# A change to a kernel

A Trainium2 kernel in raw Bass. Each change is traced through the code before it is run; then its result is given, and at the end why.

## The inputs

The reference program's inputs, by name, type and shape:

~~~text
x: float32 [1250, 1024]
src: int32 [21250]
dst: int32 [21250]
edge_type_8: int32 [21250]
L0_gnn_weight: float32 [8, 1024, 1024]
L0_gnn_root: float32 [1024, 1024]
L0_gnn_bias: float32 [1024]
L0_gnn_w_gate: float32 [2048, 1024]
L0_gnn_b_gate: float32 [1024]
L0_ffn_gate_w: float32 [8, 1024]
L0_ffn_w1: float32 [8, 1024, 256]
L0_ffn_w2: float32 [8, 256, 1024]
L0_ffn_w3: float32 [8, 1024, 256]
~~~

## The kernel

This version passes the check below. Parts that the changes do not touch are left out, as marked.

~~~python
import numpy as np
import concourse.bass as bass
from concourse import mybir
from contextlib import ExitStack
F32 = mybir.dt.float32
F32R = mybir.dt.float32r
BF16 = mybir.dt.bfloat16
I32 = mybir.dt.int32
U32 = mybir.dt.uint32
ALU = mybir.AluOpType
ACT = mybir.ActivationFunctionType
AX = mybir.AxisListType
P = 128
# ... lines 14 to 16 left out
def shapes(x, src, weight, w1, gate_w):
# ... lines 18 to 20 left out
    s["R"] = weight.shape[0]
    s["X"], _, s["H"] = w1.shape
    s["NT"] = -(-s["N"] // P)
    s["NP"] = s["NT"] * P
    s["KC"] = s["D"] // P
# ... lines 26 to 35 left out
def build_program(nc, x, src, dst, edge_type, weight, root, bias, w_gate, b_gate,
                  gate_w, w1, w2, w3, out):
    s = shapes(x, src, weight, w1, gate_w)
    N, D, R, X, H, NT, NP, KC, HC = (s[k] for k in ("N", "D", "R", "X", "H", "NT", "NP", "KC", "HC"))
    E, EFULL, EREST, ECOLS, ET, MT, MTE = (
        s[k] for k in ("E", "EFULL", "EREST", "ECOLS", "ET", "MT", "MTE"))
    LASTP = N - (NT - 1) * P
    HALF = D // 2
    assert ET % 4 == 0 and ECOLS >= EFULL + (EREST > 0) and HALF == BANK and D == 1024 and R == 8 and X == 8
    KEYS = NP * R
    BT = NT * R
    with ExitStack() as ctx:
        banks = ctx.enter_context(nc.psum_tensor("banks", [P, 8 * BANK], F32))
        psum = [banks[:, i * BANK:(i + 1) * BANK] for i in range(8)]
        def sem(name):
            return ctx.enter_context(nc.semaphore(name))
        size = {F32: 4, F32R: 4, BF16: 2, I32: 4, U32: 4}
        class Zone:
            def __init__(self, start, length):
                self.at, self.end, self.start = start, start + length, start
            def put(self, name, shape, dt):
                n = size[dt] * int(np.prod(shape[1:]))
                n = -(-n // 32) * 32
                assert self.at + n <= self.end, (name, self.at + n - self.end)
                t = nc.alloc_sbuf_tensor_at(name, shape, dt, offset=self.at)
                self.at += n
                return t
        KB = 1024
# ... lines 64 to 66 left out
        OFF_T = base + 185 * 32
        OFF_STAGE = OFF_T + 80 * KB
        OFF_YOUT = OFF_STAGE + 8 * KB
        OFF_W0 = OFF_YOUT + 8 * KB
        OFF_W1 = OFF_W0 + 32 * KB
        OFF_END = OFF_W1 + 32 * KB
# ... lines 73 to 79 left out
        tile_block = keep.put("tile_block", [P, ET], I32)
        tri = keep.put("tri", [P, P], BF16)
        ones = keep.put("ones", [P, P], BF16)
        acc = nc.alloc_sbuf_tensor_at("acc", [P, NT * D], F32, offset=OFF_END)
# ... lines 84 to 90 stand in the diff
        YX = dram("YX", (2, NP, D))
        INV = dram("INV", (KEYS, 1))
        SORTED = dram("SORTED", (P * (ET + 1), 3), I32)
        XN2 = dram("XN2", (NP, D))
# ... lines 95 to 99 left out
            def step(ins):
                count[0] += 1
                ins.then_inc(done, 1)
                eng.wait_ge(done, count[0])
            return step
        xhi = nc.alloc_sbuf_tensor_at("xhi", [P, KC, NP], F32R, offset=OFF_T)
        xlo = nc.alloc_sbuf_tensor_at("xlo", [P, KC, NP], F32R, offset=OFF_T + 4 * KC * NP)
# ... lines 107 to 114 left out
        before = z2t.put("before", [P, NT, ECOLS], F32)
# ... lines 116 to 130 left out
        x_first = nc.alloc_sbuf_tensor_at("x_first", [P, XA, D], F32, offset=OFF_W1)
# ... lines 132 to 138 left out
        xin = [sem(f"x_loaded{j}") for j in range(NT)]
# ... lines 140 to 148 left out
        stage = nc.alloc_sbuf_tensor_at("w_stage", [P, 2, 2, HALF], F32, offset=OFF_STAGE)
        w_early = nc.alloc_sbuf_tensor_at("w_early", [P, 2, 2, HALF], F32, offset=OFF_YOUT)
        yout = nc.alloc_sbuf_tensor_at("y_out", [P, 4, HALF], F32, offset=OFF_YOUT)
        whi = [nc.alloc_sbuf_tensor_at(f"whi{h}", [P, KC, HALF], F32R, offset=o)
               for h, o in enumerate((OFF_W0, OFF_W1))]
        wlo = [nc.alloc_sbuf_tensor_at(f"wlo{h}", [P, KC, HALF], F32R, offset=o + 16 * KB)
               for h, o in enumerate((OFF_W0, OFF_W1))]
        z2b = Zone(z2.at, LIMIT - z2.at)
        CPQ, SORT_R = 7, 2
        SG1 = ECOLS // (SORT_R * CPQ)
        assert SORT_R * SG1 * CPQ == ECOLS and SG1 % 2 == 0
# ... lines 160 to 166 stand in the diff
        z1 = Zone(OFF_END, LIMIT - OFF_END)
        s2hi = z1.put("s2hi", [P, KH, HN], F32R)
        s2lo = z1.put("s2lo", [P, KH, HN], F32R)
        s4hi = z1.put("s4hi", [P, KH, HN], F32R)
        s4lo = z1.put("s4lo", [P, KH, HN], F32R)
        half_v = [nc.alloc_sbuf_tensor_at(f"half_v{i}", [P, HALF], F32, offset=OFF_YOUT + 2 * KB * i) for i in range(4)]
        half_v.append(z1.put("half_v4", [P, HALF], F32))
        def summed_at(name, t):
# ... lines 175 to 181 stand in the diff
        half_u = [z1w.put(f"half_u{i}", [P, HALF], F32) for i in range(TR)]
        half_y = [z1w.put("half_y0", [P, HALF], F32),
# ... lines 184 to 198 stand in the diff
        CHAIN_A, ALONE, CHAIN_B, CHAIN_C = (0, 1, 2, 3, 4), (5, 6, 7, 0, 1), (2, 3, 4, 5, 6), (7, 0, 1, 2, 3)
        PRODUCT_BANKS = (CHAIN_A, CHAIN_A, ALONE, CHAIN_B, CHAIN_B, CHAIN_C, CHAIN_C)
        FIRST_HALF = R0 * 2 * NT
        def right(n, k):
            r, p = R0 + n // 7, n % 7
            w = TW[(r - R0) * D:(r - R0 + 1) * D, :] if p in (2, 3, 5, 6) else weight[r]
            low, wide = p in (1, 4, 5, 6), p in (3, 4, 5)
# ... lines 206 to 213 stand in the diff
        T_STEPS = 8 * (R - R0)
        t_stored = [16 + 64 * len(range(i, T_STEPS, TS)) for i in range(TS)]
        t_made, x21_moved = sem("t_weights_made"), sem("x21_moved")
        q_hi, q_lo, tile_done = sem("ring_hi_written"), sem("ring_lo_written"), sem("product_tiles_done")
        copied, summed = sem("product_tiles_copied"), sem("product_tiles_summed")
        s_raw, s_hi, s_ready = sem("x_sums_raw"), sem("x_sums_hi"), sem("x_sums_ready")
        OUTS = 48
        hy_out = [sem(f"half_y_stored{i}") for i in range(2)]
        YB, COUNT_BANK = 4, psum[7]
# ... lines 223 to 230 left out
        w_hi, w_lo = sem("w_hi_written"), sem("w_lo_written")
        y_ready, y_evac = sem("y_ready"), sem("y_evacuated")
        y_out = [sem(f"y_stored{i}") for i in range(YB)]
        cols_ready, cols_used, places_ready = (
            sem("onehots_ready"), sem("onehots_used"), sem("edge_places_ready"))
        acc_set, inv_ready, bias_in = (
            sem("acc_set"), sem("inv_ready"), sem("bias_loaded"))
        RANK_AFTER = ((0, NT - 1), (1, 3))
        FIRST_SPLITS, FIRST_LOADS = (3, 5, 7, 8), (4, 6, 8, 9)
        def w_rows(w, q, h):
            return w[2 * q * P:(2 * q + 2) * P, h * HALF:(h + 1) * HALF].rearrange("(k p) n -> p k n", p=P)
        z3 = Zone(OFF_W1 + 16 * KB, 16 * KB)
        after_acc = OFF_END + 4 * NT * D
        GR, HR, SR, SG = 6, 3, 4, 2
        gath_at = [OFF_W0 + 16 * KB + 4 * D * i for i in range(4)] + [z3.start, OFF_YOUT + 4 * KB]
        gath = [nc.alloc_sbuf_tensor_at(f"gathered{i}", [P, D], F32, offset=o) for i, o in enumerate(gath_at)]
        glo = [nc.alloc_sbuf_tensor_at(f"glo{i}", [P, D], F32R, offset=o) for i, o in enumerate(gath_at)]
# ... lines 248 to 250 left out
        LAG_SPLIT, LAG_OUT, LEAD = 3, 4, 2 * KC
# ... lines 252 to 255 left out
        g_in, G0 = pool_moved, [16 * n for n in pool_moves]
        assert GR == len(pool_moved)
        sel_ready, g_hi, g_lo, g_used, acc_done = (
            sem("sel_ready"), sem("rows_hi"), sem("rows_lo"), sem("edge_tiles_used"), sem("pairs_accumulated"))
        def steps():
            a, b = [(NT - 2, k) for k in range(KC)], [(NT - 1, k) for k in range(KC)]
            order = [(j, k) for j in range(NT - 2) for k in range(KC)] + a[:3]
            for k in range(3, KC):
                order += [b[k - 3], a[k]]
            order += b[KC - 3:]
            half, t, later = NT * KC, 0, {}
            for c in range(4 * half):
# ... lines 268 to 274 left out
                if k == KC - 1:
# ... lines 276 to 279 left out
        wghi = nc.alloc_sbuf_tensor_at("wghi", [P, KC, D], F32R, offset=OFF_T)
        wglo = nc.alloc_sbuf_tensor_at("wglo", [P, KC, D], F32R, offset=OFF_T + 32 * KB)
        za, zb, zc = (Zone(OFF_T + 64 * KB, 16 * KB), Zone(OFF_YOUT, OFF_W1 - OFF_YOUT),
# ... lines 283 to 286 left out
        zb.at += 8 * KB
# ... lines 288 to 406 left out
        def shift_logits(v, step, a, b):
            logits = LOGITS[:, a * X:b * X].rearrange("p (j e) -> p j e", e=X)
            step(v.tensor_reduce(red[:, 0, a:b], logits, AX.X, ALU.max))
            v.tensor_tensor(lg[:, a:b], logits, red[:, 0, a:b].unsqueeze(2).to_broadcast([P, b - a, X]),
                            ALU.subtract).then_inc(rt_lg, 1)
# ... lines 412 to 427 left out
        with nc.Block() as block:
            @block.sync
            def _(sp):
# ... lines 431 to 442 left out
                def load_x(*tiles):
                    for j in tiles:
                        if j == NT - 1:
                            sp.wait_ge(start_set, 1)
                        sp.dma_start(x_tile(j)[:rows(j)], x[j * P:j * P + rows(j), :]).then_inc(xin[j], 16)
# ... lines 448 to 456 left out
                def relation(r, first=False, last=False):
                    for h in range(2):
                        after = FIRST_LOADS if first and h == 0 else (0, 2, 4, 6)
                        for j in range(NT):
                            store(r, h, j)
                            if j in after:
                                q = after.index(j) + 2
                                r2, h2 = (r, h + 1) if q < 4 else (r, h + 2)
                                if h2 >= 2:
                                    r2, h2 = r2 + 1, h2 - 2
                                if not (last and r2 > r):
                                    load(r2, h2, q % 4)
                            if last and h == 0 and j == NT - 2:
                                sp.wait_ge(w_lo, R0 * 8)
                                for c in range(raw_n):
                                    load_raw(c)
                            if last and h == 1 and j < 8:
                                load_raw(raw_n + j)
                def load_raw(c):
# ... lines 476 to 478 left out
                    if c == 2 * KH:
                        for i in range(TS):
                            sp.wait_ge(t_moved[i], t_stored[i])
                    sp.dma_start(raw[:, c % raw_n], right(n, k)).then_inc(raw_in[c % raw_n], 16)
                def store_quarter(n, i):
                    s, p = n // 7, n % 7
                    at, done = (R0 + s) * NP + i * P, s * 5 * TR + i + 1
                    if p == 1:
                        sp.wait_ge(copied, (2 * s + 1) * TR + i + 1)
                        sp.dma_start(Y[at:at + P, 0:HALF], half_v[i][:]).then_inc(row_moved[i], 16)
                    if p == 4:
                        sp.wait_ge(summed, done + 2 * TR)
                        sp.dma_start(Y[at:at + P, HALF:D], half_y[i % 2][:]).then_inc(hy_out[i % 2], 16)
                    if p == 5:
                        sp.wait_ge(summed, done + 3 * TR)
                        sp.dma_start(Y[at + HN:at + HN + P, HALF:D], half_v[i][:]).then_inc(row_moved[i], 16)
                    if p == 6:
                        sp.wait_ge(summed, done + 4 * TR)
                        sp.dma_start(Y[at + HN:at + HN + P, 0:HALF], half_u[i][:]).then_inc(row_moved[i], 16)
                relation(0, first=True)
                sp.wait_ge(lo_done, 2 * NT)
                for a, part in enumerate((xhi, xlo)):
                    sp.dma_start(X21[a].rearrange("p (k n) -> p k n", n=HN),
                                 quarter(part, 1, 0).bitcast(F32)).then_inc(x21_moved, 16)
                for r in range(1, R0):
                    relation(r, last=(r == R0 - 1))
                for n in range(SN):
                    ahead = [c for c in range(KH * (n + 2) - 1, KH * (n + 3) - 1) if KH * 3 - 1 <= c < KH * SN]
                    for i in range(TR):
# ... lines 508 to 513 left out
                        if n == SN - 2 and i == 2:
                            sp.wait_ge(hy_out[0], 16 * 3 * (R - R0))
                            sp.wait_ge(hy_out[1], 16 * 2 * (R - R0))
                            sp.wait_ge(q_lo, KH * SN)
                            load(R0, 0, 0, True)
                            load(R0, 0, 1, True)
                def load3(g, q):
                    n = 4 * (g - 1) + q
                    if n < 2:
                        sp.wait_ge(w_lo, R0 * 8 + 4)
# ... lines 524 to 542 left out
                for g in range(4):
                    for j in range(NT):
# ... lines 545 to 564 left out
                        sp.dma_start(YX[g // 2, j * P:(j + 1) * P, (g % 2) * HALF:(g % 2 + 1) * HALF],
                                     yout[:, j % 2]).then_inc(y_out3[j % 2], 16)
                        if g == 0 and j < 2:
                            part = (xhi, xlo)[j]
                            sp.dma_start(quarter(part, 1, 0).bitcast(F32),
                                         X21[j].rearrange("p (k n) -> p k n", n=HN)).then_inc(x21_moved, 16)
# ... lines 571 to 601 left out
            def _(act):
# ... lines 603 to 633 left out
                split_hi(0, 0, 3, True)
                x_hi(1)
                root_of(2)
                root_of(3)
# ... lines 638 to 645 stand in the diff
                        beside_x = first and h == 0
                        after = FIRST_SPLITS if beside_x else (0, 2, 4, 6)
                        for j in range(NT):
                            evacuate(r, h, j, first)
                            if beside_x and j + 2 < NT:
                                x_hi(j + 2)
# ... lines 652 to 659 stand in the diff
                                split_hi(*((r, 1) if h == 0 else (r + 1, 0)), after.index(j), first and h == 0)
                            if 1 <= r <= SORT_R:
# ... lines 662 to 672 stand in the diff
                    if m >= TS:
                        act.wait_ge(t_moved[m % TS], 16 + 64 * (m // TS))
                    s, k, part = m // 8, m // 2 % KH, m % 2
                    for a in range(2):
                        rows_of = weight[R0 + s][a * HALF + k * P:a * HALF + (k + 1) * P, :]
                        act.dma_start(t_set[:, m % TS, a], rows_of.rearrange("p (b n) -> p b n", b=2)
                                      [:, :, part * TQ:(part + 1) * TQ]).then_inc(t_moved[m % TS], 16)
                def t_store(m):
                    s, k, part = m // 8, m // 2 % KH, m % 2
                    act.wait_ge(t_made, 4 * m + 4)
                    for a in range(2):
# ... lines 684 to 693 stand in the diff
                    if c == 0:
                        act.wait_ge(y_ready, FIRST_HALF - NT)
                    if n >= 2 and k == 0:
# ... lines 697 to 704 stand in the diff
                    act.wait_ge(tile_done, TR * n + i + 1)
                    if s:
                        act.wait_ge(row_moved[i], OUTS * s)
                    if p == 1 and not s and i < YB:
                        act.wait_ge(y_out[i], 16 * (R0 * 2 * NT // YB))
                    nc.scalar.activation((half_u if p == 0 else half_v)[i][:], psum[CHAIN_A[i]][:],
                                         ACT.Copy).then_inc(copied, 1)
                def root_part(q):
                    place, arrived, count = staged(R0, 0, q)
                    act.wait_ge(arrived, count)
                    act.wait_ge(tile_done, TR * (SN - 1))
                    nc.scalar.activation(whi3[:, 2 * q:2 * q + 2, :], place, ACT.Copy).then_inc(w_hi, 1)
# ... lines 717 to 722 stand in the diff
                            chunk_hi(KH * (n + 1) + i)
                        if n == SN - 1 and i < 4:
# ... lines 725 to 732 stand in the diff
                        act.wait_ge(w_free, 3 * (g - 1) + q + 1)
                    else:
                        act.wait_ge(y_ready3, g * NT)
                    nc.scalar.activation(whi3[:, 2 * q:2 * q + 2, :], stage[:, q % 2], ACT.Copy).then_inc(w_hi3, 1)
# ... lines 737 to 742 left out
                def evacuate3(g, j):
                    act.wait_ge(y_ready3, g * NT + j + 1)
                    if g * NT + j < 2:
                        act.wait_ge(row_moved[j], OUTS * (R - R0))
# ... lines 747 to 756 left out
                def split_hi4(n):
# ... lines 758 to 760 left out
                    nc.scalar.activation(wghi[:, 2 * q:2 * q + 2, h * HALF:(h + 1) * HALF], place,
# ... lines 762 to 788 left out
                nc.scalar.activation(gw_t[:], psum[7][:, 0:KC * X].rearrange("p (k e) -> p k e", e=X),
# ... lines 790 to 800 left out
            def _(dve):
                v = nc.vector
                def split_lo(r, h, q):
                    dve.wait_ge(w_hi, r * 8 + h * 4 + q + 1)
                    v.tensor_tensor(wlo[h][:, 2 * q:2 * q + 2, :], staged(r, h, q)[0],
                                    whi[h][:, 2 * q:2 * q + 2, :].bitcast(F32), ALU.subtract).then_inc(w_lo, 1)
                def columns(r, part, first=False):
                    g = (r - 1) * SG1 + part
                    if not first:
                        dve.wait_ge(cols_used, g)
                    at = slice(g * CPQ, (g + 1) * CPQ)
                    def equal(out, n, column):
                        return v.tensor_tensor(out, iota[:, 0:n].unsqueeze(1).to_broadcast([P, CPQ, n]),
                                               column[:, at].unsqueeze(2).to_broadcast([P, CPQ, n]), ALU.is_equal)
                    equal(oh_khi[:], BT, key_hi)
                    equal(oh_klo[:], P, key_lo).then_inc(cols_ready, 1)
                def t_make(m):
                    b11, b12, b21, b22 = (t_set[:, m % TS, a, b] for a in range(2) for b in range(2))
                    dve.wait_ge(t_moved[m % TS], 16 + 64 * (m // TS) + 32)
                    v.tensor_tensor(b22, b22, b12, ALU.subtract).then_inc(t_made, 1)
                    v.tensor_tensor(b12, b12, b11, ALU.subtract).then_inc(t_made, 1)
                    dve.wait_ge(t_made, 4 * m + 2)
                    v.tensor_tensor(b11, b22, b11, ALU.add).then_inc(t_made, 1)
                    dve.wait_ge(t_made, 4 * m + 3)
                    v.tensor_tensor(b21, b21, b11, ALU.subtract).then_inc(t_made, 1)
                def edge_places():
# ... lines 827 to 869 left out
                    for g, js in enumerate(groups):
# ... lines 871 to 874 left out
                        for n, j in enumerate(js):
# ... lines 876 to 889 left out
                    step(v.tensor_tensor(fval[:, 0], fval[:, 0], fval[:, 1], ALU.subtract))
                    v.tensor_tensor(place_at[:], fval[:, 0], posf[:], ALU.add).then_inc(places_ready, 1)
                step1 = chain(dve)
                v.memset(x_last[96:P, NT - 1 - XA, :], 0.0).then_inc(start_set, 1)
                step1(v.memset(src_i[:], 0))
                step1(v.memset(typ_i[:], 0))
                v.memset(dst_i[:], -1).then_inc(start_set, 1)
                step1(v.memset(ones_f[:], 1.0))
                def normalize(g):
                    a, b = LN_GROUPS[g]
                    for j in range(a, b):
                        dve.wait_ge(xin[j], 16)
                        v.bn_stats(stat[:, j, 0, :], x_tile(j)[:, 0:HALF])
                        step1(v.bn_stats(stat[:, j, 1, :], x_tile(j)[:, HALF:D]))
                        step1(v.bn_aggr(aggr[:, j, :], stat[:, j, :, :].rearrange("p a b -> p (a b)")))
                    v.tensor_scalar(tmp10[:, 0, a:b], aggr[:, a:b, 1], EPS, None, ALU.add).then_inc(var_ready, 1)
                    step1(v.tensor_copy(mean[:, a:b], aggr[:, a:b, 0]))
                    dve.wait_ge(sqrt_ready, g + 1)
                    dve.wait_ge(var_ready, g + 1)
                    step1(v.reciprocal(tmp10[:, 2, a:b], tmp10[:, 1, a:b]))
                    step1(v.tensor_tensor(tmp10[:, 3, a:b], tmp10[:, 2, a:b], tmp10[:, 2, a:b], ALU.mult))
                    step1(v.tensor_tensor(tmp10[:, 3, a:b], tmp10[:, 3, a:b], tmp10[:, 0, a:b], ALU.mult))
                    step1(v.tensor_scalar(tmp10[:, 3, a:b], tmp10[:, 3, a:b], -0.5, 1.5, ALU.mult, ALU.add))
                    step1(v.tensor_tensor(rstd[:, a:b], tmp10[:, 3, a:b], tmp10[:, 2, a:b], ALU.mult))
                    for j in range(a, b):
                        v.tensor_scalar(x_tile(j), x_tile(j), mean[:, j:j + 1], rstd[:, j:j + 1],
                                        ALU.subtract, ALU.mult).then_inc(norm_ready, 1)
                def x_lo(*tiles):
                    for n in (n for j in tiles for n in (2 * j, 2 * j + 1)):
# ... lines 919 to 921 left out
                        v.tensor_tensor(xlo[at], psum[4 + n % 4][:].rearrange("p (k n) -> p k n", k=4),
                                        xhi[at].bitcast(F32), ALU.subtract).then_inc(lo_done, 1)
                normalize(0)
                split_lo(0, 0, 0)
                normalize(1)
                split_lo(0, 0, 1)
                x_lo(0)
                split_lo(0, 0, 2)
                split_lo(0, 0, 3)
# ... lines 931 to 933 left out
                for j in range(NT):
                    if j + 2 < NT:
                        x_lo(j + 2)
                    if j + 4 < len(LN_GROUPS):
                        normalize(j + 4)
# ... lines 939 to 962 stand in the diff
                    v.tensor_tensor(ring_lo[n % 2][:, k], raw[:, c % raw_n], ring_hi[n % 2][:, k].bitcast(F32),
                                    ALU.subtract).then_inc(q_lo, 1)
                def f(part):
                    return part[:].bitcast(F32)
                def both(out, a, b, op):
                    return v.tensor_tensor(out[:], f(a), f(b), op)
                def less_hi(m, hi, low, total):
# ... lines 970 to 1017 stand in the diff
                    dve.wait_ge(tile_done, TR * n + i + 1)
                    if p == 2:
                        dve.wait_ge(copied, 2 * s * TR + i + 1)
                        ins = v.tensor_tensor(half_u[i][:], bank[:], half_u[i][:], ALU.add)
# ... lines 1022 to 1035 left out
                    ins.then_inc(summed, 1)
                def root_low(q):
                    dve.wait_ge(w_hi, R0 * 8 + q + 1)
                    v.tensor_tensor(wlo3[:, 2 * q:2 * q + 2, :], staged(R0, 0, q)[0],
# ... lines 1040 to 1046 stand in the diff
                                root_low(q)
                        if n % 7 >= 2:
                            sum_tile(n, i)
                v = nc.vector
                def split_lo3(g, q):
                    dve.wait_ge(w_hi3, 4 * (g - 1) + q + 1)
                    v.tensor_tensor(wlo3[:, 2 * q:2 * q + 2, :], stage[:, q % 2],
                                    whi3[:, 2 * q:2 * q + 2, :].bitcast(F32), ALU.subtract).then_inc(w_lo3, 1)
# ... lines 1055 to 1062 left out
                def edges_lo(t):
                    dve.wait_ge(g_hi, t + 1)
                    v.scalar_tensor_tensor(glo[t % GR][:], gath[t % GR][:], edge_w[:, t:t + 1],
                                           ghi[:, t % HR].bitcast(F32), ALU.mult, ALU.subtract).then_inc(g_lo, 1)
# ... lines 1067 to 1075 left out
                dve.wait_ge(row_moved[4], OUTS * (R - R0))
# ... lines 1077 to 1090 left out
                def split_lo4(n):
                    h, q = n // 4, n % 4
                    dve.wait_ge(w_hi4, n + 1)
                    at = (slice(None), slice(2 * q, 2 * q + 2), slice(h * HALF, (h + 1) * HALF))
                    v.tensor_tensor(wglo[at], wg_staged(n)[0], wghi[at].bitcast(F32), ALU.subtract).then_inc(w_lo4, 1)
# ... lines 1096 to 1098 left out
                def u_low(j):
                    for g in range(2):
                        dve.wait_ge(uhi_done, 2 * j + g + 1)
                        at = (slice(None), j % 2, slice(g * BANK, (g + 1) * BANK))
                        v.tensor_tensor(ulo[at], psum[g][:], uhi[at].bitcast(F32), ALU.subtract).then_inc(ulo_done, 1)
                def x_norm(j):
                    i = j % 2
                    dve.wait_ge(x_in[i], 16 * (j // 2 + 1))
                    v.tensor_scalar(xn[:, i], xr[:, i], mean[:, j:j + 1], rstd[:, j:j + 1],
                                    ALU.subtract, ALU.mult).then_inc(xn_done, 1)
                def finish(j):
# ... lines 1110 to 1118 left out
                    step1(v.tensor_tensor(th[:, i], th[:, i], zg[:, i], ALU.mult))
# ... lines 1120 to 1130 left out
                    step1(v.tensor_scalar(rs[:, 1:2], ag2[:, 1:2], EPS, None, ALU.add))
                    step1(v.tensor_scalar(rs_i[:, 0:1], rs[:, 1:2].bitcast(I32), 1, None, ALU.arith_shift_right))
                    step1(v.tensor_scalar(rs_i[:, 1:2], rs_i[:, 0:1], -1.0, float(0x5F3759DF), ALU.mult, ALU.add))
                    y = rs_i[:, 1:2].bitcast(F32)
                    for n in range(3):
                        step1(v.scalar_tensor_tensor(rs[:, 2:3], y, rs[:, 0:1], y, ALU.mult, ALU.mult))
                        step1(v.scalar_tensor_tensor(rs[:, 3:4], rs[:, 2:3], 1.5, y, ALU.add, ALU.mult))
                        y = rs[:, 3:4]
                    v.tensor_scalar(xn2[:, i], x1[:, i], ag2[:, 0:1], rs[:, 3:4],
                                    ALU.subtract, ALU.mult).then_inc(xn2_done, 1)
# ... lines 1141 to 1161 left out
                shift_logits(v, step1, 0, EARLY)
                step1(v.tensor_scalar(past[:, 0:1], lanes[:], float(LASTP), float(X), ALU.is_ge, ALU.mult))
# ... lines 1164 to 1166 left out
                step1(v.tensor_scalar(lane_row[:], lanes[:], 1.0, None, ALU.add))
                step1(v.tensor_scalar(tok_f[:], iota[:, 0:NT], float(P), lane_row[:], ALU.mult, ALU.add))
# ... lines 1169 to 1171 left out
                step1(choose(v, step1, 0, EARLY))
                step1(v.tensor_copy(sc[:, 0, 0:EARLY], top[:, 0:EARLY, 0:2]))
                step1(v.tensor_tensor(sc[:, 1, 0:EARLY], top[:, 0:EARLY, 0:2], sc[:, 0, 0:EARLY].bitcast(F32), ALU.subtract))
            @block.gpsimd
            def _(pool):
# ... lines 1177 to 1195 left out
                pool.dma_start(SORTED[0:P * ET, :].rearrange("(p t) a -> p t a", t=ET), edges[:]).then_inc(list_back, 16)
                pool.wait_ge(list_back, 16)
                for c in range(SCOLS):
                    if c >= LF:
                        pool.wait_ge(list_moved[c % LF], 16 * (c // LF))
                    nc.gpsimd.indirect_dma_start(
                        out=SORTED, out_offset=bass.IndirectOffsetOnAxis(ap=place_at[:, c:c + 1], axis=0),
                        in_=entry[:, c], in_offset=None).then_inc(list_moved[c % LF], 16)
                for i in range(LF):
# ... lines 1205 to 1211 stand in the diff
                    nc.gpsimd.indirect_dma_start(
                        out=edge_w[:, t:t + 1], out_offset=None, in_=INV,
                        in_offset=bass.IndirectOffsetOnAxis(ap=edges[:, t, 2:3], axis=0)).then_inc(w_gathered[t % 2], 16)
                for i in range(2):
                    pool.wait_ge(w_gathered[i], 16 * (LISTED[i] + ET // 2))
                pool.wait_ge(tile_done, TR * (SN - 4))
                pool.dma_start(acc[:, 0:D], bias.partition_broadcast(P)).then_inc(bias_in, 16)
                pool.wait_ge(bias_in, 16)
                for j in range(1, NT):
                    if j == TR:
                        pool.wait_ge(tile_done, TR * (SN - 2))
                    nc.gpsimd.tensor_copy(acc[:, j * D:(j + 1) * D], acc[:, 0:D]).then_inc(acc_set, 1)
                for i in range(YB):
                    pool.wait_ge(y_out[i], 16 * (R0 * 2 * NT // YB))
                for i in range(TR):
                    pool.wait_ge(row_moved[i], OUTS * (R - R0))
                pool.wait_ge(hy_out[0], 16 * 3 * (R - R0))
                pool.wait_ge(hy_out[1], 16 * 2 * (R - R0))
                pool.wait_ge(tile_done, TR * SN)
# ... lines 1231 to 1237 left out
                for j in range(NT):
# ... lines 1239 to 1241 left out
                    nc.gpsimd.tensor_tensor(th[:, i], th[:, i], xn[:, i], ALU.subtract).then_inc(diff_done, 1)
# ... lines 1243 to 1246 left out
            def _(pe):
                def product(r, h, j, first=False, sorts=False):
# ... lines 1249 to 1255 left out
                    for k in range(KC):
# ... lines 1257 to 1260 left out
                        ins = pe.matmul(psum[slot][:], xlo[:, k, at], whi[h][:, k], start=False, stop=(k == KC - 1))
                        if k == KC - 1:
                            ins.then_inc(y_ready, 1)
                        c = (h * NT + j) * KC + k
                        part = c * SG1 // (2 * NT * KC)
                        if sorts and (c + 1) * SG1 // (2 * NT * KC) > part:
                            columns(r, part, r == 1 and part == 0, r == SORT_R and part == SG1 - 1)
                def columns(r, part, first=False, last=False):
                    pe.wait_ge(cols_ready, (r - 1) * SG1 + part + 1)
                    for i in range(CPQ):
                        ins = pe.matmul(COUNT_BANK[:, 0:BT], oh_klo[:, i], oh_khi[:, i], start=first and i == 0,
                                        stop=last and i == CPQ - 1, skip_group_check=True)
                    ins.then_inc(cols_used, 1)
                def ranks(left, done):
                    pe.wait_ge(onehot_ready, 1)
                    for g, js in enumerate(groups):
# ... lines 1277 to 1292 left out
                def relation(r, sorts, start=False):
                    for h in range(2):
                        for j in range(NT):
                            product(r, h, j, start, sorts)
                            if start and h == 0 and j + 2 < NT:
                                turn(j + 2)
                            if start and (h, j) == RANK_AFTER[0]:
                                ranks(ones, totals_done)
                            if start and (h, j) == RANK_AFTER[1]:
                                pe.wait_ge(totals_read, 1)
                                ranks(tri, tri_done)
                relation(0, False, start=True)
                for r in range(1, R0):
                    relation(r, r <= SORT_R)
                def bank_free(n, i):
# ... lines 1308 to 1315 left out
                    if p == 2 and i in (1, 2):
                        pe.wait_ge(inv_ready, 1)
# ... lines 1318 to 1324 left out
                        pe.wait_ge(summed, sums + TR + i + 1)
                    if p == 5 and i < 3:
                        pe.wait_ge(summed, sums + i + 3)
                    if p == 5 and i >= 3:
# ... lines 1329 to 1335 stand in the diff
                    more = p in (1, 4, 6)
                    if LEFT_READY[p]:
                        pe.wait_ge(s_ready, LEFT_READY[p])
                    for i in range(TR):
                        bank_free(n, i)
                        bank, at = psum[PRODUCT_BANKS[p][i]], slice(i * P, (i + 1) * P)
                        for k in range(KH):
                            if i == 0:
                                pe.wait_ge(q_lo, KH * n + k + 1)
                            pe.matmul(bank[:], hi[:, k, at], ring_hi[n % 2][:, k], start=(k == 0 and not more),
                                      stop=False, skip_group_check=True)
                            pe.matmul(bank[:], hi[:, k, at], ring_lo[n % 2][:, k], start=False, stop=False,
                                      skip_group_check=True)
                            ins = pe.matmul(bank[:], low[:, k, at], ring_hi[n % 2][:, k], start=False,
                                            stop=(k == KH - 1), skip_group_check=True)
                        ins.then_inc(tile_done, 1)
                def product3(g, j, k):
                    if k == 0 and g * NT + j < 2:
                        pe.wait_ge(summed, 5 * TR * (R - R0) - TR + CHAIN_C.index(j) + 1)
                    if k % 2 == 0 and g == 0 and j == 0:
                        pe.wait_ge(w_lo, R0 * 8 + k // 2 + 1)
                    if k == 0 and g * NT + j >= 2:
                        pe.wait_ge(y_evac3, g * NT + j - 1)
                    if g == 0 and j == TR and k == 0:
                        pe.wait_ge(x21_moved, 64)
# ... lines 1361 to 1365 left out
                    ins = pe.matmul(psum[j % 2][:], xlo[:, k, at], whi3[:, k], start=False, stop=(k == KC - 1))
                    if k == KC - 1:
# ... lines 1368 to 1370 left out
                def edges(t):
                    n = t // GROUP
                    if t == 0:
                        pe.wait_ge(summed, 5 * TR * (R - R0))
# ... lines 1375 to 1445 left out
        with nc.Block() as block:
# ... lines 1447 to 1563 left out
            def _(dve):
# ... lines 1565 to 1622 left out
                def split_w13(e, c):
# ... lines 1624 to 1626 left out
                    v.tensor_tensor(w13lo[:, e % 2, at], raw13[:, at], w13hi[:, e % 2, at].bitcast(F32),
                                    ALU.subtract).then_inc(w13_ready[c], 1)
                def split_w2(e):
# ... lines 1630 to 1632 left out
                    v.tensor_tensor(w2lo[:, e % 2], raw2[:], w2hi[:, e % 2].bitcast(F32), ALU.subtract).then_inc(w2_ready, 1)
# ... lines 1634 to 1811 left out
~~~

## The check

Each version is built for the chip and then run in the instruction-level simulator with its race detector on. The run must end, and the outputs must be finite and agree with the reference within bounds. A version can fail by a data race, a semaphore race, a deadlock, NaN or inf, wrong values, a read of memory that it has not written, or a refusal by the build. The simulator fills memory that was never written with NaN and refuses most reads of bytes that still belong to an earlier tile. The race detector takes semaphore waits and drains, with what follows from them, as order. Queue order serves between TensorE's matmuls and transposes, except in the row-tile case below; on another engine it does not order a compute instruction's write after an earlier compute instruction's read, whatever the distance. It also counts as data races, when nothing orders them, two engines on one PSUM bank and 32-partition quadrant, reads included; two matmuls from different row tiles of one tiling mode into one bank and quadrant; and two Pool instructions in which different Q7 cores both read or both write the same 16 partitions, the cores being counted from each operand's start partition. A wait on an engine's compute instruction covers its earlier compute instructions. Most reads of SBUF or PSUM bytes last written under another tensor's name are refused, padding included.

## Change 1, to the kernel above

~~~diff
--- before.py
+++ after.py
@@ -84,7 +84,7 @@
         def dram(name, shape, dt=F32):
             return nc.dram_tensor(name, shape, dt, kind="Internal").ap()
         Y = dram("Y", (R * NP, D))
-        R0 = R // 2
+        R0 = 3
         HN = NP // 2
         TW = dram("TW", ((R - R0) * D, D))
         X21 = dram("X21", (2, P, KC // 2 * HN))
@@ -160,7 +160,7 @@
         oh_klo = z2b.put("oh_klo", [P, CPQ, P], BF16)
         oh_khi = z2b.put("oh_khi", [P, CPQ, BT], BF16)
         inv = z2b.put("inv", [P, BT], F32)
-        TS, TQ = 3, HALF // 2
+        TS, TQ = 6, HALF // 2
         t_set = z2b.put("t_set", [P, TS, 2, 2, TQ], F32)
         KH, TR = KC // 2, NT // 2
         SN = 7 * (R - R0)
@@ -175,7 +175,6 @@
             return nc.alloc_sbuf_tensor_at(name, [P, KH, HN], F32, offset=t)
         s2sum, s4sum = summed_at("s2sum", OFF_END + 10 * KB), summed_at("s4sum", OFF_END + 30 * KB)
         s3sum = summed_at("s3sum", OFF_W1 + 10 * KB)
-        xlo_sum = nc.alloc_sbuf_tensor_at("xlo_sum", [P, KC, NP], F32, offset=OFF_T + 4 * KC * NP)
         z1w = Zone(OFF_W1, 32 * KB)
         s3hi = z1w.put("s3hi", [P, KH, HN], F32R)
         s3lo = z1w.put("s3lo", [P, KH, HN], F32R)
@@ -184,15 +183,14 @@
                   nc.alloc_sbuf_tensor_at("half_y1", [P, HALF], F32, offset=OFF_STAGE + 6 * KB)]
         raw_n = 3
         raw = nc.alloc_sbuf_tensor_at("raw_chunk", [P, raw_n, HALF], F32, offset=OFF_STAGE)
-        ring_hi = [nc.alloc_sbuf_tensor_at(f"ring_hi{i}", [P, KH, HALF], F32R, offset=OFF_W0 + 16 * KB * i)
+        ring_hi = [nc.alloc_sbuf_tensor_at(f"ring_hi{i}", [P, KH, HALF], F32R, offset=OFF_W0 + 16 * KB * ((i + SN) % 2))
                    for i in range(2)]
-        ring_lo = [nc.alloc_sbuf_tensor_at(f"ring_lo{i}", [P, KH, HALF], F32R, offset=OFF_W0 + 16 * KB * i + 8 * KB)
+        ring_lo = [nc.alloc_sbuf_tensor_at(f"ring_lo{i}", [P, KH, HALF], F32R, offset=OFF_W0 + 16 * KB * ((i + SN) % 2) + 8 * KB)
                    for i in range(2)]
         whi3 = nc.alloc_sbuf_tensor_at("whi3", [P, KC, HALF], F32R, offset=OFF_W0)
         wlo3 = nc.alloc_sbuf_tensor_at("wlo3", [P, KC, HALF], F32R, offset=OFF_W1)
         def quarter(x, a, b):
             return x[:, b * KH:(b + 1) * KH, a * HN:(a + 1) * HN]
-        s1sum = quarter(xlo_sum, 1, 0)
         LEFT = ((quarter(xhi, 0, 0), quarter(xlo, 0, 0)), (quarter(xhi, 0, 1), quarter(xlo, 0, 1)),
                 (s2hi, s2lo), (quarter(xhi, 1, 0), quarter(xlo, 1, 0)), (s4hi, s4lo), (s3hi, s3lo),
                 (quarter(xhi, 1, 1), quarter(xlo, 1, 1)))
@@ -206,8 +204,8 @@
             return w[low * HALF + k * P:low * HALF + (k + 1) * P, wide * HALF:(wide + 1) * HALF]
         pool_moved = [sem(f"pool_transfers_landed{i}") for i in range(6)]
         LF = 4
-        t_moved, list_moved, list_back, w_gathered = xin[6:6 + TS], pool_moved[:LF], pool_moved[LF], pool_moved[:2]
-        inv_stored = xin[6 + TS]
+        t_moved, list_moved, list_back, w_gathered = xin[6:] + xin[:2], pool_moved[:LF], pool_moved[LF], pool_moved[:2]
+        inv_stored = sem("counts_stored")
         SCOLS = EFULL + (EREST > 0)
         LISTED = [len(range(i, SCOLS, LF)) for i in range(LF)]
         pool_moves = [n + (ET // 2 if i < 2 else 0) for i, n in enumerate(LISTED)] + [2, 0]
@@ -638,8 +636,8 @@
                 def relation(r, first=False, last=False):
                     if r == 1:
                         act.wait_ge(places_ready, 1)
-                        t_load(0)
-                        t_load(1)
+                        for m in range(4):
+                            t_load(m)
                     elif 1 < r <= SORT_R:
                         t_turn((r - 1) * SG1)
                     for h in range(2):
@@ -652,8 +650,6 @@
                             if beside_x and j + 4 < len(LN_GROUPS):
                                 root_of(j + 4)
                             if last and h == 1:
-                                if j in (3, 6):
-                                    sum_hi((3, 6).index(j))
                                 if j < 8:
                                     chunk_hi(j)
                             elif j in after:
@@ -662,11 +658,6 @@
                                 for part in range(1, SG1):
                                     if t_time(part) == h * NT + j + 1:
                                         t_turn((r - 1) * SG1 + part)
-                            if last and h == 0 and j < 9:
-                                t_turn(SORT_R * SG1 + j)
-                            if last and h == 0 and j == 1:
-                                act.wait_ge(inv_ready, 1)
-                                act.dma_start(INV.rearrange("(a b) c -> a (b c)", b=BT), inv[:]).then_inc(inv_stored, 16)
                 def t_time(part):
                     return (part * 2 * NT * 10 // SG1 + 4) // 10
                 def t_load(m):
@@ -684,10 +675,13 @@
                         at = s * D + a * HALF + k * P
                         act.dma_start(TW[at:at + P, :].rearrange("p (b n) -> p b n", b=2)
                                       [:, :, part * TQ:(part + 1) * TQ], t_set[:, m % TS, a]).then_inc(t_moved[m % TS], 16)
-                def t_turn(m):
-                    t_store(m - 1)
-                    if m + 1 < T_STEPS:
-                        t_load(m + 1)
+                def t_turn(g):
+                    for m in (2 * g - 2, 2 * g - 1):
+                        if m < T_STEPS:
+                            t_store(m)
+                    for m in (2 * g + 2, 2 * g + 3):
+                        if m < T_STEPS:
+                            t_load(m)
                 def chunk_hi(c):
                     n, k = c // KH, c % KH
                     act.wait_ge(raw_in[c % raw_n], 16 * (c // raw_n + 1) + raw_first[c % raw_n])
@@ -697,8 +691,11 @@
                         act.wait_ge(tile_done, TR * (n - 1))
                     nc.scalar.activation(ring_hi[n % 2][:, k], raw[:, c % raw_n], ACT.Copy).then_inc(q_hi, 1)
                 def sum_hi(m):
-                    hi, total = ((s2hi, s2sum), (s4hi, s4sum), (s3hi, s3sum), (LEFT[3][0], s1sum))[m]
-                    act.wait_ge(s_raw, m + 1)
+                    hi, total = ((s2hi, s2sum), (LEFT[3][0], s4sum), (s3hi, s3sum), (s4hi, s4sum))[m]
+                    if m == 0:
+                        act.wait_ge(list_back, 32)
+                        act.wait_ge(inv_stored, 16)
+                    act.wait_ge(s_raw, (1, 2, 2, 3)[m])
                     nc.scalar.activation(hi[:], total[:], ACT.Copy).then_inc(s_hi, 1)
                 def copy(n, i):
                     s, p = n // 7, n % 7
@@ -717,6 +714,8 @@
                 relation(0, first=True)
                 for r in range(1, R0):
                     relation(r, last=(r == R0 - 1))
+                act.wait_ge(inv_ready, 1)
+                act.dma_start(INV.rearrange("(a b) c -> a (b c)", b=BT), inv[:]).then_inc(inv_stored, 16)
                 for n in range(SN):
                     for i in range(TR):
                         if 1 <= n < SN - 1 and i < KH:
@@ -725,8 +724,9 @@
                             root_part(i)
                         if n % 7 < 2:
                             copy(n, i)
-                        if n == 0 and i in (2, 4):
-                            sum_hi(i // 2 + 1)
+                        for m, at in enumerate(((0, 4), (0, 4), (1, 0), (2, 1))):
+                            if at == (n, i):
+                                sum_hi(m)
                 def split_hi3(g, q):
                     act.wait_ge(w_in3[q % 2], 16 * (2 * (g - 1) + q // 2 + 1))
                     if q < 3:
@@ -939,24 +939,8 @@
                     if j in FIRST_SPLITS:
                         split_lo(0, 1, FIRST_SPLITS.index(j))
                 edge_places()
-                SPLIT_PARTS, T_SORT = (0, 1, 3, 4), SORT_R * SG1
-                assert T_STEPS == T_SORT + 8
-                def relation(r, sorts, start=False):
-                    for h in range(2):
-                        for part in range(SG1 // 2):
-                            if sorts:
-                                g = (r - 1) * SG1 + h * SG1 // 2 + part
-                                columns(r, h * SG1 // 2 + part, g == 0)
-                                t_make(g)
-                            if part in SPLIT_PARTS and not (start and h == 0):
-                                split_lo(*((r, 1) if h == 0 else (r + 1, 0)), SPLIT_PARTS.index(part))
-                relation(0, False, start=True)
-                for r in range(1, 1 + SORT_R):
-                    relation(r, True)
-                step = step1
-                dve.wait_ge(cols_used, SG1 * SORT_R)
-                step(v.tensor_scalar(inv[:], COUNT_BANK[:, 0:BT], 1.0, None, ALU.max))
-                v.reciprocal(inv[:], inv[:]).then_inc(inv_ready, 1)
+                SPLIT_PARTS = (0, 1, 3, 4)
+                assert T_STEPS <= 2 * SORT_R * SG1 and SORT_R == R0 - 1
                 def chunk_lo(c):
                     n, k = c // KH, c % KH
                     dve.wait_ge(q_hi, c + 1)
@@ -970,48 +954,61 @@
                     dve.wait_ge(s_hi, m + 1)
                     both(low, total, hi, ALU.subtract).then_inc(s_ready, 1)
                 (a11h, a11l), (a12h, a12l), (a21h, a21l), (a22h, a22l) = LEFT[0], LEFT[1], LEFT[3], LEFT[6]
-                for r in range(1 + SORT_R, R0):
-                    for q in range(4):
-                        split_lo(r, 1, q)
-                        if r == R0 - 1:
-                            for m in (T_SORT + 2 * q, T_SORT + 2 * q + 1):
-                                t_make(m)
-                    if r < R0 - 1:
-                        for q in range(4):
-                            split_lo(r + 1, 0, q)
-                for i in range(TS):
-                    dve.wait_ge(t_moved[i], t_stored[i])
-                dve.wait_ge(inv_stored, 32)
-                dve.wait_ge(list_back, 32)
-                step(both(s4sum, a21h, a21l, ALU.add))
-                step(both(s4sum, s4sum, a22h, ALU.add))
-                step(both(s4sum, s4sum, a22l, ALU.add))
-                chunk_lo(0)
-                step(both(s2sum, s4sum, a11h, ALU.subtract))
-                both(s2sum, s2sum, a11l, ALU.subtract).then_inc(s_raw, 1)
-                chunk_lo(1)
-                chunk_lo(2)
-                less_hi(0, s2hi, s2lo, s2sum)
-                chunk_lo(3)
-                dve.wait_ge(s_ready, 1)
-                step(both(s4sum, a12h, s2hi, ALU.subtract))
-                step(both(s4sum, s4sum, s2lo, ALU.subtract))
-                both(s4sum, s4sum, a12l, ALU.add).then_inc(s_raw, 1)
-                chunk_lo(4)
-                chunk_lo(5)
-                less_hi(1, s4hi, s4lo, s4sum)
-                chunk_lo(6)
-                chunk_lo(7)
+                CHUNKS_AT = ((), (0,), (1, 2), (3, 4), (5,), (6, 7))
+                def sums_early(part):
+                    if part == 3:
+                        for i in range(TS):
+                            dve.wait_ge(t_moved[i], t_stored[i])
+                        step1(both(s4sum, a21h, a21l, ALU.add))
+                        step1(both(s4sum, s4sum, a22h, ALU.add))
+                    if part == 4:
+                        step1(both(s4sum, s4sum, a22l, ALU.add))
+                        step1(both(s2sum, s4sum, a11h, ALU.subtract))
+                    if part == 5:
+                        both(s2sum, s2sum, a11l, ALU.subtract).then_inc(s_raw, 1)
+                def relation(r, sorts, start=False, last=False):
+                    for h in range(2):
+                        for part in range(SG1 // 2):
+                            if sorts:
+                                g = (r - 1) * SG1 + h * SG1 // 2 + part
+                                columns(r, h * SG1 // 2 + part, g == 0)
+                                for m in (2 * g, 2 * g + 1):
+                                    if m < T_STEPS:
+                                        t_make(m)
+                            if part in SPLIT_PARTS and not (start and h == 0) and not (last and h == 1):
+                                split_lo(*((r, 1) if h == 0 else (r + 1, 0)), SPLIT_PARTS.index(part))
+                            if last and h == 1:
+                                for c in CHUNKS_AT[part]:
+                                    chunk_lo(c)
+                                sums_early(part)
+                relation(0, False, start=True)
+                for r in range(1, R0):
+                    relation(r, True, last=(r == R0 - 1))
+                step = step1
+                dve.wait_ge(cols_used, SG1 * SORT_R)
+                step(v.tensor_scalar(inv[:], COUNT_BANK[:, 0:BT], 1.0, None, ALU.max))
+                v.reciprocal(inv[:], inv[:]).then_inc(inv_ready, 1)
                 dve.wait_ge(y_ready, FIRST_HALF)
                 step(both(s3sum, a11h, a21h, ALU.subtract))
                 step(both(s3sum, s3sum, a21l, ALU.subtract))
+                dve.wait_ge(x21_moved, 32)
                 both(s3sum, s3sum, a11l, ALU.add).then_inc(s_raw, 1)
-                dve.wait_ge(x21_moved, 32)
-                step(both(s1sum, a21h, a21l, ALU.add))
-                step(both(s1sum, s1sum, a22h, ALU.add))
-                both(s1sum, s1sum, a22l, ALU.add).then_inc(s_raw, 1)
+                less_hi(0, s2hi, s2lo, s2sum)
+                chunk_lo(8)
+                chunk_lo(9)
+                less_hi(1, a21h, a21l, s4sum)
+                dve.wait_ge(s_ready, 2)
+                step(both(s4sum, a12h, s2hi, ALU.subtract))
+                chunk_lo(10)
+                chunk_lo(11)
+                step(both(s4sum, s4sum, s2lo, ALU.subtract))
+                both(s4sum, s4sum, a12l, ALU.add).then_inc(s_raw, 1)
                 less_hi(2, s3hi, s3lo, s3sum)
-                less_hi(3, a21h, a21l, s1sum)
+                chunk_lo(12)
+                chunk_lo(13)
+                less_hi(3, s4hi, s4lo, s4sum)
+                chunk_lo(14)
+                chunk_lo(15)
                 def sum_tile(n, i):
                     s, p = n // 7, n % 7
                     bank, at = psum[PRODUCT_BANKS[p][i]], s * 5 * TR + i + 1
@@ -1040,7 +1037,7 @@
                                     whi3[:, 2 * q:2 * q + 2, :].bitcast(F32), ALU.subtract).then_inc(w_lo, 1)
                 for n in range(SN):
                     for i in range(TR):
-                        if 1 <= n < SN - 1 and i < KH:
+                        if 3 <= n < SN - 1 and i < KH:
                             chunk_lo(KH * (n + 1) + i)
                         if n == SN - 1 and i < 3:
                             for q in ((0, 1), (2,), (3,))[i]:
@@ -1205,7 +1202,7 @@
                     pool.wait_ge(list_moved[i], 16 * LISTED[i])
                 pool.dma_start(edges[:], SORTED[0:P * ET, :].rearrange("(p t) a -> p t a", t=ET)).then_inc(list_back, 16)
                 pool.wait_ge(list_back, 32)
-                pool.wait_ge(inv_stored, 32)
+                pool.wait_ge(inv_stored, 16)
                 for t in range(ET):
                     if t >= 2:
                         pool.wait_ge(w_gathered[t % 2], 16 * (LISTED[t % 2] + t // 2))
@@ -1329,7 +1326,7 @@
                         pe.wait_ge(summed, sums + 2 * TR + i - 2)
                     if p == 6:
                         pe.wait_ge(summed, sums + 3 * TR + i + 1)
-                LEFT_READY = (0, 0, 1, 4, 2, 3, 0)
+                LEFT_READY = (0, 0, 1, 2, 4, 3, 0)
                 for n in range(SN):
                     p = n % 7
                     hi, low = LEFT[p]
~~~

### Trace

**Step 1. The diff in order.**
- `R0` goes from 4 to 3. `SN` = 7·5 = 35, `FIRST_HALF` = 60, `TW` and `T_STEPS` grow.
- `TS` goes from 3 to 6, so `t_set` doubles in `z2b`.
- `xlo_sum` and `s1sum` go.
- The two ring places swap through `(i + SN) % 2`.
- `t_moved` becomes `xin[6:] + xin[:2]`, and `inv_stored` gets its own semaphore.
- ACT: `t_load`/`t_turn` work in pairs, the `INV` store moves, and `sum_hi` gets new order, targets and waits.
- DVE: one `relation` carries columns, `t_make`, chunks and early sums, and the sums are reordered.
- The chunk loop starts at `n` = 3, Pool waits for 16, and `LEFT_READY` changes.

**Step 2. Sizes.** `CHAIN_A` has five banks, so `TR` = 5 and `NT` = 10; `KC` = 8 and `KH` = 4. The old `assert T_STEPS == T_SORT + 8` with 32 steps gives `SG1` = 12. The new assert is 40 <= 48 with `SORT_R` = 2 = `R0 - 1`, which holds. Each half has six parts, matching the six entries of `CHUNKS_AT`.

`t_set` is 6·4·256·4 = 24 KiB. `z1` proves at least 42 KiB above `OFF_END`, but `z2.at` is left out, so the total cannot be formed.

**Step 3. Is the `t_set` ring counted right?** Per step, two loads and two stores add 64 to a slot's semaphore, over 16 from the x load. ACT issues loads 0 to 3 at r = 1. `t_turn(1)` stores 0, 1 and loads 4, 5. `t_turn(2)` stores 2, 3 and loads 6, whose wait is 16 + 64 on slot 0. DVE group `g` makes 2g and 2g+1, loaded at turn g-1.

The middle boundary is `t_turn(12)`, which stores 22 and 23, made in group 11, and loads 26 and 27. The last makes are 38 and 39 at g = 19; they are stored by turn 20. For part 8, `t_time` = (133 + 4)//10 = 13, hence h = 1, j = 2. `xin[6:]` gives four and `xin[:2]` two, six in all. Their old waits, `dve.wait_ge(xin[j], 16)`, precede `places_ready`, which ACT awaits before the first `t_load`. No printed wait confuses these increments.

**Step 4. Can the last sorting relation deadlock?** PE issues columns part p once c+1 reaches about 13.3(p+1). Part 6 falls in h = 1, j = 1; part 7 in j = 3; part 8 at the end of j = 4; part 9 in j = 6; part 10 in j = 8.

`load_raw(3)` presumably waits for chunk 0's low part (its guard is left out). That is made at DVE part 7, after PE j = 1. Chunks 1 and 2 come after PE j = 3, releasing loads 4 and 5 for `chunk_hi(4)` and `chunk_hi(5)` at j = 4 and 5. Chunks 3 and 4 come after j = 4, releasing loads 6 and 7.

Load 8 at SP j = 5 wants all `t_stored`, issued by ACT at j = 2, and chunk 5 after PE j = 6. SP is then behind, but four `yout` buffers still allow evacuations to j = 9. Chunks 6 and 7 follow PE j = 8. DVE part 9 awaits `t_moved` only after posting its columns. The chain closes forward, with no cycle.

**Step 5. Do the early sums overwrite live data?** `s2sum` is at `OFF_END` + 10..20 KiB and `s4sum` at 30..40 KiB. They are now written at h = 1 parts 3 to 5, before `inv_ready` and the list return. DVE first waits `t_moved[i], t_stored[i]`, which frees `t_set`.

The one-hots, keys, `inv` and lists would be hit only if they lay within those ranges. Their placement depends on `z2.at`, left out. The first write to `s2hi` (0..10 KiB) waits `list_back` 32 and `inv_stored` 16, which fits those tensors lying there. `inv_stored` also implies `cols_used` 24 through `inv_ready`. This remains the open risk, without a printed contradiction.

**Step 6. Is storing s1 over the a21 quarter ordered?** ACT now copies `s4sum` into `LEFT[3][0]`, the same bytes the first products and the X21 DMA read. It waits `s_raw` >= 2. DVE makes that second increment after `y_ready` 60 and `x21_moved` 32, and after both `step` calls reading a21. So products, DMA and DVE reads are all done. `less_hi(1, a21h, a21l, s4sum)` follows `s_hi` 2. Products 0 and 1 read only `quarter(·,0,0)` and `(·,0,1)`.

**Step 7. Is `s4sum` reused safely?** The rewrite with `a12h - s2hi` follows `s_ready` 2. The earlier `s_hi` 2 wait covers ACT's read. `s2lo`, read later, is ordered by the same wait. `sum_hi(3)` waits `s_raw` 3. The low parts s2lo, s3lo and s4lo sit exactly on their sums, elementwise in place.

`s_ready` order is s2, s1, s3, s4; `LEFT_READY` = (0,0,1,2,4,3,0) gives p = 3 s1, p = 4 s4 and p = 5 s3. Every value matches its operand, and s1 - a11, a11 - a21 and a12 - s2 are formed with the earlier signs.

**Step 8. Do ACT, DVE and PE interleave afterwards?** At (0,4) ACT does `sum_hi(0)` and `sum_hi(1)`. At n = 1 it does chunk 8, copy, then `sum_hi(2)`, so `s_hi` = 3. DVE does less 0, chunks 8 and 9, less 1, chunks 10 and 11, less 2. At n = 2, `chunk_hi(12)` needs `tile_done` 10, and PE's n = 1 needs only chunks up to 7 and ACT copies. `sum_hi(3)` at (2,1) follows chunk 13, before DVE's less 3; chunks 14 and 15 come at i = 2, 3. `chunk_lo(16)` then starts at n = 3, with no chunk skipped or doubled. `sum_tile(2, ·)` is late, but nothing up to chunk 15 waits for it.

**Step 9. Odd SN.** The last product, n = 34, uses ring index 0, now at `OFF_W0` + 16 KiB. `whi3` covers the first 16 KiB, used by n = 33, and `root_part` waits `TR * (SN - 1)`. Without the swap this would race. At the beginning, chunk 0 waits `y_ready` 50, when the h = 0 weights are free. Pool's `SN - 4` covers n = 30, p = 2, the last s2 use; `SN - 2` covers n = 32, p = 4, the last s4 use. `y_out` is 60/4 = 15 stores per buffer, whole.

**Step 10. Moved INV store.** ACT waits `inv_ready`, which DVE posts after part 11; that part needs chunk 7, which ACT made at j = 7. Pool's gathers wait 16 on the fresh semaphore. DVE writes `inv` before it and nothing overwrites it before `sum_hi(0)`'s `inv_stored` wait, given the placement of step 5. Bank assignment in `bank_free` for 60 instead of 80 first tiles is left out.

**Step 11. Weighing.** No fault follows from the printed lines. The riskiest changed access is the write of s1 over the a21 quarter, closed by `dve.wait_ge(x21_moved, 32)` before the `s_raw` increment. The early `s2sum` write over an unseen `z2` layout remains. The forecast is a pass, with a data race as the likeliest alternative.

Verdict before the run: it passes the check (chance of passing: 77 in 100).

### Result

The version passed the check. It also gave the right result on a Trainium2 chip.

## Why change 1 passed

A near version failed with a data race:

~~~text
RaceCondition: Single-core race (core 0)
WRITE(whi3_125) without proper synchronization with prior op READ(ring_hi0_121) which is PE instruction #3739, but this WRITE is only synchronized with PE instructions through #3736.
Prior Instruction I-13752 :  PE Matmult out=[dt.float32@banks_set+3584:[[4096, 128], [1, 512]]] in=[dt.float32r@ring_hi0_121_set:[[2048, 128], [1, 512]], dt.float32r@xlo_61_set+5760:[[10240, 128], [1, 128]]] start_tensor_calc=False stop_tensor_calc=False tile_size=(128, 128) tile_position=(0, 0) 
[cut]
~~~

From that version to this one:

~~~diff
--- before.py
+++ after.py
@@ -184,7 +184,7 @@
         raw_n = 3
         raw = nc.alloc_sbuf_tensor_at("raw_chunk", [P, raw_n, HALF], F32, offset=OFF_STAGE)
-        ring_hi = [nc.alloc_sbuf_tensor_at(f"ring_hi{i}", [P, KH, HALF], F32R, offset=OFF_W0 + 16 * KB * i)
+        ring_hi = [nc.alloc_sbuf_tensor_at(f"ring_hi{i}", [P, KH, HALF], F32R, offset=OFF_W0 + 16 * KB * ((i + SN) % 2))
                    for i in range(2)]
-        ring_lo = [nc.alloc_sbuf_tensor_at(f"ring_lo{i}", [P, KH, HALF], F32R, offset=OFF_W0 + 16 * KB * i + 8 * KB)
+        ring_lo = [nc.alloc_sbuf_tensor_at(f"ring_lo{i}", [P, KH, HALF], F32R, offset=OFF_W0 + 16 * KB * ((i + SN) % 2) + 8 * KB)
                    for i in range(2)]
         whi3 = nc.alloc_sbuf_tensor_at("whi3", [P, KC, HALF], F32R, offset=OFF_W0)
~~~

The easiest break is parity. `R0 = 3` raises `SN = 7 * (R - R0)` from 28 to 35, so the last product, n = 34, uses ring index `n % 2` = 0. `whi3` takes 16 KiB from `OFF_W0`, and `root_part` writes it after only `tile_done, TR * (SN - 1)` = 170, which covers products 0 to 33. The last product may still be reading its ring.

The near version kept ring 0 at `OFF_W0`. Its message says `WRITE(whi3_125)` is synchronized only through PE #3736, while #3739 read `ring_hi0_121`. The matmul is identified by its operands: output offset 3584 is 7·512, bank 7, and `xlo_61_set+5760` is 4·1280 + 640, `quarter(xlo, 1, 1)` at k = 0. That is p = 6, which n = 34 has.

The passing lines use `16 * KB * ((i + SN) % 2)`. With `SN` = 35, ring 0 lies at `OFF_W0` + 16 KiB and ring 1 under `whi3`; ring 1's last reader is n = 33, which the wait of 170 covers. In the original kernel `SN` = 28 was even, so the last product used ring 1, already at +16 KiB.

The rule comes from the code and the message: a wait orders a write only after the reads its count covers.

The trace in hindsight. The forecast was right. Step 9 decided it: it set `TR * (SN - 1)` against n = 34's ring place and said "Without the swap this would race", which the near version's run confirms.

Steps 2, 5 and 10 rested in part on left-out lines: the end of `z2`, its layout under the early sums, and the head of `bank_free`. Step 4 guessed the guard of `load_raw`. The pass settles the space and deadlock doubts, and in the simulator the overlap of the early `s2sum` and `s4sum` writes. The last step ranked the a21 overwrite as riskiest; the only failure shown lies in the ring.

To carry over. When a change alters how many steps a two-slot ring serves, recompute which slot the last step uses, and check any buffer that reuses a slot's bytes after a wait one step short of the end.
